# A change to a kernel

A Trainium2 kernel in raw Bass. Each change is traced through the code before it is run; then its result is given, and at the end why.

## The inputs

The reference program's inputs, by name, type and shape:

~~~text
r_x: int32 [16384, 39]
L0_rec_emb_table: float32 [1014000, 64]
L0_rec_lin_table: float32 [1014000, 1]
L0_rec_lin_bias: float32 [1]
L0_rec_sparse_var: float32 [39, 64]
L0_rec_Wt: float32 [39, 64, 64]
L0_rec_bt: float32 [39, 64]
L0_rec_W1: float32 [2496, 400]
L0_rec_b1: float32 [400]
L0_rec_g1: float32 [400]
L0_rec_be1: float32 [400]
L0_rec_W2: float32 [400, 400]
L0_rec_b2: float32 [400]
L0_rec_g2: float32 [400]
L0_rec_be2: float32 [400]
L0_rec_W3: float32 [400, 400]
L0_rec_b3: float32 [400]
L0_rec_g3: float32 [400]
L0_rec_be3: float32 [400]
L0_rec_Wout: float32 [400, 1]
L0_rec_bout: float32 [1]
~~~

## The kernel

This version passes the check below. Lines that stand in the diff are not repeated here, as marked.

~~~python
import concourse.bass as bass
from concourse import mybir
from contextlib import ExitStack
F32 = mybir.dt.float32
I32 = mybir.dt.int32
U8 = mybir.dt.uint8
ALU = mybir.AluOpType
ACT = mybir.ActivationFunctionType
AX = mybir.AxisListType
P = 128
F = 39
E = 64
EW = E + 1
H = 400
LAYERS = 3
H1 = H + E
H2 = H1 + 1
PAIRS = 20
FP = 2 * PAIRS
CHUNKS = 5
CP = PAIRS // CHUNKS
CF = 2 * CP
KH = 100
HK = H // KH
# ... lines 25 to 32 stand in the diff
PER_STAGE = BODY // STAGES
STAGE_ROWS = HALF * max(sum(len(fs) for fs in HW_FIELDS[PER_STAGE * s:PER_STAGE * (s + 1)]) for s in range(STAGES))
# ... lines 35 to 56 stand in the diff
            return ctx.enter_context(nc.sbuf_tensor(name, shape, dt))
        def pb(name, shape):
            return ctx.enter_context(nc.psum_tensor(name, shape, F32))
        def sem(name):
# ... lines 61 to 77 stand in the diff
        bt_by_o = sb("bt_by_o", [P, E])
# ... lines 79 to 90 stand in the diff
        out_bias = sb("out_bias", [P, 1])
        xT = sb("xT", [P, 2, CP, P])
        z = sb("z", [P, H2])
        hT = sb("hT", [KH, HK, P])
        parts = sb("parts", [P, 2, PARTS])
        weighed = sb("weighed", [P, PARTS])
        logit = sb("logit", [P, 1])
        logits = sb("logits", [P, TILES])
        probs = sb("probs", [P, TILES])
        x_ps = [pb(f"x_ps{i}", [P, CP, P]) for i in range(2)]
        q_ps = [pb(f"q_ps{i}", [P, CP, P]) for i in range(2)]
        h_ps = [pb(f"h_ps{i}", [P, 512]) for i in range(2)]
        y_ps = pb("y_ps", [P, 512])
        zT_ps = pb("zT_ps", [P, HK, P])
        gram_banks = (q_ps[0].ap(), q_ps[1].ap(), h_ps[0].ap().rearrange("p (j n) -> p j n", j=CP),
                      h_ps[1].ap().rearrange("p (j n) -> p j n", j=CP),
                      y_ps.ap().rearrange("p (j n) -> p j n", j=CP))
# ... lines 108 to 114 stand in the diff
        rest_idx_in = sem("rest_idx_in")
        gate_in = sem("gate_in")
        w1_in = [sem(f"w1_in{c}") for c in range(CHUNKS)]
        wt_in = sem("wt_in")
        w23_in = sem("w23_in")
        affine_in = sem("affine_in")
# ... lines 121 to 132 stand in the diff
        bt_ready = sem("bt_ready")
        gram_done = sem("gram_done")
        gram_gated = sem("gram_gated")
        gram_transposed = sem("gram_transposed")
        gram_ready = sem("gram_ready")
        setup_step = sem("setup_step")
        gather_ready = sem("gather_ready")
        gathers_begun = sem("gathers_begun")
        fetches_begun = sem("fetches_begun")
        rows_transposed = sem("rows_transposed")
        xT_ready = sem("xT_ready")
        lin_summed = sem("lin_summed")
        chunk_multiplied = sem("chunk_multiplied")
        q_summed = sem("q_summed")
        z_scaled = sem("z_scaled")
        z_ready = sem("z_ready")
        sum_squared = sem("sum_squared")
        z_transposed = sem("z_transposed")
        hT_ready = sem("hT_ready")
        y_ready = sem("y_ready")
        mlp_ready = sem("mlp_ready")
        logit_ready = sem("logit_ready")
        logit_stored = sem("logit_stored")
# ... lines 156 to 162 stand in the diff
            blocks = -(-n // REGS)
            for b in range(blocks):
# ... lines 165 to 171 stand in the diff
                    first = eng.snap(reg, donate=True, min_val=0, max_val=HW_BYTES - ROW_BYTES)
                    eng.dma_start(rows[p:p + 1, u % 2, f // 2, col:col + EW].bitcast(U8),
                                  hw_bytes[f][bass.ds(first, ROW_BYTES)].unsqueeze(0)).then_inc(hw_rows_in[u], 16)
        def fetch_bodies(eng, name, q):
            for s in range(STAGES):
                load_stage(eng, q, 0, s)
            with eng.Fori(0, BODIES - 1) as i:
                for s in range(STAGES):
                    eng.wait_ge(stage_in[q][s], i * 16 + 16)
                    eng.sem_inc(fetches_begun, 1)
# ... lines 182 to 192 stand in the diff
        block = ctx.enter_context(nc.Block())
        @block.sync
# ... lines 195 to 200 stand in the diff
            for c in range(CHUNKS):
# ... lines 202 to 209 stand in the diff
            sp.wait_ge(stored, 16)
        @block.gpsimd
        def _(pool):
            def gather(u, c, last=False):
                slot = u % 2
                landed = last_rows_in[u] if c == CHUNKS - 1 else rows_in[slot][c]
                for f in fields_of(c):
                    if f in hw_fields(u, last):
                        continue
                    pool.indirect_dma_start(
                        rows[:, slot, f // 2, f % 2 * EW:(f % 2 + 1) * EW], None, table,
                        bass.IndirectOffsetOnAxis(ap=index[:, slot, f:f + 1], axis=0),
                    ).then_inc(landed, 16)
            with pool.Fori(0, BODIES - 1) as i:
                for u in range(BODY):
                    for c in range(CHUNKS):
                        pool.wait_ge(gather_ready, i * (BODY * CHUNKS) + (u * CHUNKS + c + 1))
                        pool.sem_inc(gathers_begun, 1)
                        gather(u, c)
            for u in range(BODY):
                for c in range(CHUNKS):
                    pool.wait_ge(gather_ready, (BODIES - 1) * (BODY * CHUNKS) + (u * CHUNKS + c + 1))
                    gather(u, c, last=True)
        @block.tensor
        def _(pe):
            def transpose_rows(body, u, c):
                slot = u % 2
                if c == CHUNKS - 1:
                    last = u in GATHERED_LAST and isinstance(body, int) and body == BODIES - 1
                    if not last:
                        pe.wait_ge(hw_rows_in[u], (body + 1) * (16 * P * len(HW_FIELDS[u])))
                    pe.wait_ge(last_rows_in[u], (body + 1) * (16 * (len(fields_of(c)) - len(HW_FIELDS[u])))
                               + (16 * len(HW_FIELDS[u]) if last else 0))
# ... lines 243 to 249 stand in the diff
            def multiply(t, slot, c, first=False):
                buf = (slot * CHUNKS + c) % 2
# ... lines 252 to 257 stand in the diff
                                     start=(k == 0), stop=(k == PAIRS - 1))
                    last = nc.tensor.matmul(q_ps[buf][:, j, :], xT[:, buf, j, :],
                                            wt_sb[:, k, :], start=True, stop=True)
                last.then_inc(chunk_multiplied, 1)
            def transpose_z(t, layer):
                pe.wait_ge(z_ready, t * LAYERS + layer + 1)
                for j in range(HK):
                    last = nc.tensor.transpose(zT_ps[0:KH, j, :], z[:, KH * j:KH * (j + 1)], identity)
                last.then_inc(z_transposed, 1)
            def hidden(t, layer):
                pe.wait_ge(hT_ready, t * 2 + layer + 1)
                for j in range(HK):
                    last = nc.tensor.matmul(y_ps[:, 0:H], hT[:, j, :], w23_sb[:, layer, j, :],
                                            start=(j == 0), stop=(j == HK - 1))
                last.then_inc(y_ready, 1)
            def tile(body, u):
                t, slot = body * BODY + u, u % 2
                transpose_rows(body, u, 0)
                multiply(t, slot, 0)
                transpose_rows(body, u, 1)
                transpose_z(t - 1, 0)
                multiply(t, slot, 1)
                transpose_rows(body, u, 2)
                hidden(t - 1, 0)
                multiply(t, slot, 2)
                transpose_rows(body, u, 3)
                transpose_z(t - 1, 1)
                multiply(t, slot, 3)
                transpose_rows(body, u, 4)
                hidden(t - 1, 1)
                multiply(t, slot, 4)
            def warm(n):
                for _ in range(n):
                    nc.tensor.matmul(x_ps[0][:, 0, :], identity, identity, start=True, stop=True)
            def last_tile(body, u):
                t, slot = body * BODY + u, u % 2
                transpose_rows(body, u, 0)
                multiply(t, slot, 0)
                transpose_z(t - 1, 0)
                transpose_rows(body, u, 1)
                hidden(t - 1, 0)
                multiply(t, slot, 1)
                transpose_rows(body, u, 2)
                transpose_z(t - 1, 1)
                multiply(t, slot, 2)
                hidden(t - 1, 1)
                transpose_rows(body, u, 3)
                multiply(t, slot, 3)
                transpose_rows(body, u, 4)
                multiply(t, slot, 4)
                warm(WARM_AFFINE)
                transpose_z(t, 0)
                warm(WARM_RELU)
                hidden(t, 0)
                warm(WARM_AFFINE)
                transpose_z(t, 1)
                warm(WARM_RELU)
                hidden(t, 1)
            def gram():
                pe.wait_ge(wt_in, 32)
                for c in range(CHUNKS):
                    for j in range(CP):
                        k = CP * c + j
                        nc.tensor.matmul(gram_banks[c][:, j, :], wt_sb[:, k, :], wt_sb[:, k, :], start=True, stop=True)
                        last = nc.tensor.matmul(zT_ps[:, 0, k:k + 1], wt_sb[:, k, :], bt_col_sb[:, k:k + 1],
                                                start=True, stop=True)
                last.then_inc(gram_done, 1)
                pe.wait_ge(bt_ready, 3)
                nc.tensor.matmul(zT_ps[:, 1, 0:E], ones[:, :], bt_by_o[:, :], start=True, stop=True)
                nc.tensor.matmul(zT_ps[:, 2, 0:1], ones[:, :], bt_norm[:, :], start=True, stop=True).then_inc(gram_done, 1)
# ... lines 328 to 343 stand in the diff
                for u in range(1, BODY):
                    tile(i, u)
                tile(i + 1, 0)
            for u in range(1, BODY - 1):
                tile(BODIES - 1, u)
            last_tile(BODIES - 1, BODY - 1)
        @block.vector
        def _(dve):
# ... lines 352 to 368 stand in the diff
                src = (t + 2) * F + fs[0]
                dve.wait_ge(q_summed, t * CHUNKS + c + 1)
                dve.wait_ge(lin_summed, t * CHUNKS + c + 1)
                nc.vector.tensor_tensor(index[:, slot, fs[0]:fs[-1] + 1], rx_sb[:, bass.ds(src, len(fs))],
                                        offsets[:, fs[0]:fs[-1] + 1], ALU.add).then_inc(gather_ready, 1)
            def leave(t, slot, c):
                sum_q(t, slot, c)
                sum_lin(t, slot, c)
                next_index(t, slot, c)
            def affine(t, layer, ps, width, to):
                nc.vector.tensor_tensor(ps, ps, scale_sb[:, layer, 0:width], ALU.mult).then_inc(z_scaled, 1)
                dve.wait_ge(z_scaled, t * LAYERS + layer + 1)
                nc.vector.tensor_tensor(to, ps, shift_sb[:, layer, 0:width], ALU.add).then_inc(z_ready, 1)
            def affine_1(t, slot):
                affine(t, 0, h_ps[slot][:, 0:H2], H2, z[:, :])
                dve.wait_ge(z_ready, t * LAYERS + 1)
                nc.vector.scalar_tensor_tensor(z[:, H:H1], z[:, H:H1], 1.0, z[:, H:H1], ALU.mult, ALU.mult,
                                               accum_out=parts[:, slot, SSQ:SSQ + 1]).then_inc(sum_squared, 1)
            def affine_2(t):
                dve.wait_ge(y_ready, t * 2 + 1)
                affine(t, 1, y_ps[:, 0:H], H, z[:, 0:H])
            def relu(t, layer):
                dve.wait_ge(z_transposed, t * 2 + layer + 1)
                nc.vector.tensor_scalar(hT[:, :, :], zT_ps[0:KH, :, :], 0.0, None, ALU.max).then_inc(hT_ready, 1)
            def finish(t, slot):
                dve.wait_ge(y_ready, t * 2 + 2)
                affine(t, 2, y_ps[:, 0:H], H, y_ps[:, 0:H])
                dve.wait_ge(z_ready, t * LAYERS + 3)
                nc.vector.scalar_tensor_tensor(y_ps[:, 0:H], y_ps[:, 0:H], 0.0, wout_sb[:, :], ALU.max, ALU.mult,
                                               accum_out=parts[:, slot, MLP:MLP + 1]).then_inc(mlp_ready, 1)
# ... lines 399 to 423 stand in the diff
                affine_1(t, slot)
                leave(t, slot, CHUNKS - 1)
                relu(t, 0)
# ... lines 427 to 448 stand in the diff
                                    offsets[:, :].unsqueeze(1).to_broadcast([P, 2, F]),
                                    ALU.add).then_inc(gather_ready, 2 * CHUNKS)
# ... lines 451 to 457 stand in the diff
            nc.vector.memset(shift_sb[:, 0, H1:H2], 0.0)
            nc.vector.memset(ones[:, :], 1.0).then_inc(bt_ready, 1)
            dve.wait_ge(const_in, 16)
            dve.wait_ge(wt_in, 32)
            nc.vector.tensor_reduce(bt_sum[:, :], bt_col_sb[:, :], AX.X, ALU.add).then_inc(setup_step, 1)
            nc.vector.scalar_tensor_tensor(bt_square[:, :], bt_col_sb[:, :], 1.0, bt_col_sb[:, :], ALU.mult, ALU.mult,
                                           accum_out=bt_norm[:, :]).then_inc(bt_ready, 1)
            nc.vector.tensor_tensor(bt_by_o[:, :], identity[:, 0:E], identity[:, E:2 * E], ALU.add).then_inc(setup_step, 1)
            dve.wait_ge(setup_step, 2)
            nc.vector.tensor_tensor(bt_by_o[:, :], bt_by_o[:, :], bt_sum[:, :].to_broadcast([P, E]),
                                    ALU.mult).then_inc(bt_ready, 1)
            dve.wait_ge(gate_sig_done, 1)
            nc.vector.scalar_tensor_tensor(gate_sb[:, :], gate_sig[:, :], 0.001, gate_sig[:, :],
                                           ALU.is_gt, ALU.mult).then_inc(gate_done, 1)
# ... lines 472 to 479 stand in the diff
                nc.vector.tensor_copy(wt_sb[:, CP * c:CP * (c + 1), :], gram_banks[c]).then_inc(gram_ready, 1)
            nc.vector.tensor_scalar(w1_sb[:, :, H1:H2], zT_ps[:, 0, 0:PAIRS].unsqueeze(2), 2.0, None,
                                    ALU.mult).then_inc(gram_ready, 1)
# ... lines 483 to 495 stand in the diff
                                    ALU.add).then_inc(setup_step, 1)
            dve.wait_ge(setup_step, 7)
            nc.vector.scalar_tensor_tensor(out_bias[:, :], zT_ps[:, 2, 0:1], -0.5, bias_sum[:, :], ALU.mult,
# ... lines 499 to 523 stand in the diff
            fetch_bodies(act, "act", ACT_Q)
            act.wait_ge(logit_stored, TILES)
            nc.scalar.activation(probs[:, :], logits[:, :], ACT.Sigmoid, bias=out_bias[:, :]).then_inc(probs_ready, 1)
def kernel(r_x, L0_rec_emb_table, L0_rec_lin_table, L0_rec_lin_bias, L0_rec_sparse_var, L0_rec_Wt, L0_rec_bt,
           L0_rec_W1, L0_rec_b1, L0_rec_g1, L0_rec_be1, L0_rec_W2, L0_rec_b2, L0_rec_g2, L0_rec_be2,
           L0_rec_W3, L0_rec_b3, L0_rec_g3, L0_rec_be3, L0_rec_Wout, L0_rec_bout):
    import numpy as np
    import concourse.bacc as bacc
    from concourse.bass_utils import run_bass_kernel_spmd
    asnp = np.asarray
    B = r_x.shape[0]
    V = L0_rec_emb_table.shape[0]
    emb = asnp(L0_rec_emb_table).reshape(F, V // F, E)
    lin = asnp(L0_rec_lin_table).reshape(F, V // F, 1)
    table = np.empty((F, V // F, EW), np.float32)
    table[0::2, :, 0:1], table[0::2, :, 1:] = lin[0::2], emb[0::2]
    table[1::2, :, :E], table[1::2, :, E:] = emb[1::2], lin[1::2]
    table = table.reshape(V, EW)
    consts = np.zeros((P, C_END), np.float32)
    consts[:, C_ID:C_ID + P] = np.eye(P, dtype=np.float32)
    consts[:, C_COEF + LIN:C_COEF + LIN + CHUNKS] = 1.0
# ... lines 545 to 562 stand in the diff
    bodies = B // P // BODY
    tiles = asnp(r_x).reshape(2, HALF, bodies, BODY, F)
    rx_hw = np.zeros((bodies + 1, 2, STAGES, STAGE_ROWS), np.int32)
    for u, fs in enumerate(HW_FIELDS):
# ... lines 567 to 580 stand in the diff
        "bt_col": bt.reshape(PAIRS, P).T,
        "w2": asnp(L0_rec_W2),
        "w3": asnp(L0_rec_W3),
        "gain": np.stack([asnp(L0_rec_g1), asnp(L0_rec_g2), asnp(L0_rec_g3)]),
        "bias": np.stack([asnp(L0_rec_b1), asnp(L0_rec_b2), asnp(L0_rec_b3)]),
        "beta": np.stack([asnp(L0_rec_be1), asnp(L0_rec_be2), asnp(L0_rec_be3)]),
        "wout": asnp(L0_rec_Wout).reshape(-1),
        "scalars": np.concatenate([asnp(L0_rec_lin_bias), asnp(L0_rec_bout)]),
    }
    arrays = {n: np.ascontiguousarray(a) for n, a in arrays.items()}
    nc = bacc.Bacc("TRN2", target_bir_lowering=False, num_devices=1)
# ... lines 592 to 598 stand in the diff
~~~

## The check

Each version is built for the chip and then run in the instruction-level simulator with its race detector on. The run must end, and the outputs must be finite and agree with the reference within bounds. A version can fail by a data race, a semaphore race, a deadlock, NaN or inf, wrong values, a read of memory that it has not written, or a refusal by the build. The simulator fills memory that was never written with NaN and refuses most reads of bytes that still belong to an earlier tile. The race detector takes semaphore waits and drains, with what follows from them, as order. Queue order serves between TensorE's matmuls and transposes, except in the row-tile case below; on another engine it does not order a compute instruction's write after an earlier compute instruction's read, whatever the distance. It also counts as data races, when nothing orders them, two engines on one PSUM bank and 32-partition quadrant, reads included; two matmuls from different row tiles of one tiling mode into one bank and quadrant; and two Pool instructions in which different Q7 cores both read or both write the same 16 partitions, the cores being counted from each operand's start partition. A wait on an engine's compute instruction covers its earlier compute instructions. Most reads of SBUF or PSUM bytes last written under another tensor's name are refused, padding included.

## Change 1, to the kernel above

~~~diff
--- before.py
+++ after.py
@@ -25,8 +25,9 @@
 BN_INV = 1.0 / (1.0 + 1e-05) ** 0.5
 SP_Q, ACT_Q = 0, 1
 HALF = P // 2
-HW_SHORT = (2, 6, 10, 14, 15)
-HW_FIELDS = tuple((F - 1,) if u in HW_SHORT else (F - 2, F - 1) for u in range(16))
+COL_FIELD = F - 1
+HW_SHORT = (2, 5, 8, 11, 14, 15)
+HW_FIELDS = tuple((F - 2,) if u in HW_SHORT else (F - 3, F - 2) for u in range(16))
 BODY = len(HW_FIELDS)
 GATHERED_LAST = (13, 14, 15)
 STAGES = 4
@@ -35,22 +36,36 @@
 HW_N = 2 * STAGES * STAGE_ROWS
 REGS = 32
 ROW_BYTES = 4 * EW
-LIN, TSQ, SSQ, MLP, PARTS = 0, CHUNKS, 2 * CHUNKS, 2 * CHUNKS + 1, 2 * CHUNKS + 2
-C_ID, C_COEF, C_END = 0, P, P + PARTS
+COL_GROUP = 16
+COL_GROUPS = P // COL_GROUP
+COL_AHEAD = 2
+COL_Y = 512 - H
+LO_PASSES = 2
+LO = LO_PASSES * P
+LIN, TSQ, SSQ, MLP = 0, CHUNKS, 2 * CHUNKS, 2 * CHUNKS + 1
+COL_TSQ, COL_LIN, PARTS = 2 * CHUNKS + 2, 2 * CHUNKS + 3, 2 * CHUNKS + 4
+C_ID, C_COEF, C_LO = 0, P, P + PARTS
+C_HALF = C_LO + LO_PASSES
+C_END = C_HALF + 1
 WARM_AFFINE, WARM_RELU = 6, 3
 def fields_of(c):
-    return range(CF * c, min(CF * (c + 1), F))
+    return range(CF * c, min(CF * (c + 1), COL_FIELD))
+def row_pairs(c):
+    return CP if c < CHUNKS - 1 else CP - 1
 def hw_fields(u, last):
     return () if last and u in GATHERED_LAST else HW_FIELDS[u]
 def stage_at(u):
     return HALF * sum(len(HW_FIELDS[v]) for v in range(u // PER_STAGE * PER_STAGE, u))
-def deepfm_kernel(nc, table, hw_table_37, hw_table_38, rx, rx_hw, field_offsets, consts, gate, w1, wt, bt_col, w2, w3, gain, bias, beta,
-                  wout, scalars, hw_index, out):
+def deepfm_kernel(nc, table, hw_table_36, hw_table_37, col_table, col_lin, rx, rx_hw, rx_col, field_offsets, consts, hi_iota, gate,
+                  w1, wt, bt_col, w2, w3, gain, bias, beta, wout, scalars, hw_index, col_index, col_keys, out):
     TILES = rx.shape[1] // F
     PAIR_LOOPS = (TILES - 2) // 2
     BODIES = TILES // BODY
-    HW_BYTES = hw_table_38.shape[0] * ROW_BYTES
-    assert TILES % BODY == 0 and BODY % 2 == 0 and BODIES >= 2 and rx_hw.shape[0] == BODIES + 1
+    HW_BYTES = hw_table_37.shape[0] * ROW_BYTES
+    COLS = col_table.shape[1]
+    HIS = col_lin.shape[2]
+    HW_WORDS = (BODIES + 1) * HW_N // P
+    assert TILES % BODY == 0 and BODY % 2 == 0 and BODIES >= 2
     ctx = ExitStack()
     with ctx:
         def sb(name, shape, dt=F32):
@@ -61,17 +76,30 @@
             return ctx.enter_context(nc.semaphore(name))
         rx_sb = sb("rx_sb", [P, (TILES + 2) * F], I32)
         index = sb("index", [P, 2, F], I32)
-        rows = sb("rows", [P, 2, PAIRS, 2 * EW])
+        rows = sb("rows", [P, 2, PAIRS - 1, 2 * EW])
         offsets = sb("offsets", [P, F])
         const_sb = sb("const_sb", [P, C_END])
-        hw_offset = sb("hw_offset", [BODIES + 1, HW_N], I32)
-        stage = [[sb(f"stage{q}_{s}", [1, STAGE_ROWS], I32) for s in range(STAGES)] for q in range(2)]
+        hw_offset = sb("hw_offset", [P, HW_WORDS], I32)
+        stages = sb("stages", [2 * STAGES, STAGE_ROWS], I32)
+        stage = [[stages[STAGES * q + s:STAGES * q + s + 1, :] for s in range(STAGES)] for q in range(2)]
+        col_sb = sb("col_sb", [P, COLS])
+        col_lin_sb = sb("col_lin_sb", [P, LO_PASSES, HIS])
+        hi_iota_sb = sb("hi_iota_sb", [P, HIS])
+        col_raw = sb("col_raw", [TILES, P], I32)
+        col_first = sb("col_first", [TILES, P], I32)
+        col_key = sb("col_key", [TILES, 2, P])
+        col_stage = [sb(f"col_stage{s}", [1, P], I32) for s in range(2)]
+        keys = [sb(f"keys{s}", [P, 2, P]) for s in range(2)]
+        one_hot = sb("one_hot", [P, LO_PASSES, P])
+        col_mask = sb("col_mask", [P, P])
+        hi_raw = sb("hi_raw", [P, TILES], I32)
+        hi_all = sb("hi_all", [P, TILES])
+        hi_now = sb("hi_now", [P, 2])
         gate_raw = sb("gate_raw", [P, PAIRS])
         gate_sig = sb("gate_sig", [P, PAIRS])
         gate_sb = sb("gate_sb", [P, PAIRS])
         w1_sb = sb("w1_sb", [P, PAIRS, H2])
         wt_sb = sb("wt_sb", [P, PAIRS, P])
-        gated_gram = sb("gated_gram", [P, PAIRS, P])
         ones = sb("ones", [P, P])
         bt_col_sb = sb("bt_col_sb", [P, PAIRS])
         bt_sum = sb("bt_sum", [P, 1])
@@ -79,12 +107,9 @@
         bt_square = sb("bt_square", [P, PAIRS])
         bt_norm = sb("bt_norm", [P, 1])
         w23_sb = sb("w23_sb", [KH, 2, HK, H])
-        gain_raw = sb("gain_raw", [P, LAYERS, H])
-        bias_raw = sb("bias_raw", [P, LAYERS, H])
         beta_raw = sb("beta_raw", [P, LAYERS, H])
         scale_sb = sb("scale_sb", [P, LAYERS, H2])
         shift_sb = sb("shift_sb", [P, LAYERS, H2])
-        shift_part = sb("shift_part", [P, LAYERS, H])
         wout_sb = sb("wout_sb", [P, H])
         scalars_sb = sb("scalars_sb", [P, 2])
         bias_sum = sb("bias_sum", [P, 1])
@@ -108,7 +133,7 @@
         identity = const_sb[:, C_ID:C_ID + P]
         coefs = const_sb[:, C_COEF:C_COEF + PARTS]
         hw_bytes = {f: one.rearrange("v e -> (v e)").bitcast(U8)
-                    for f, one in ((F - 2, hw_table_37), (F - 1, hw_table_38))}
+                    for f, one in ((F - 3, hw_table_36), (F - 2, hw_table_37))}
         first_idx_in = sem("first_idx_in")
         offsets_in = sem("offsets_in")
         const_in = sem("const_in")
@@ -121,12 +146,26 @@
         out_in = sem("out_in")
         hw_raw_in = sem("hw_raw_in")
         hw_index_out = sem("hw_index_out")
+        col_in = sem("col_in")
+        col_raw_in = sem("col_raw_in")
+        col_keys_out = sem("col_keys_out")
+        col_lin_in = sem("col_lin_in")
+        col_stage_in = [sem(f"col_stage_in{s}") for s in range(2)]
+        keys_in = [sem(f"keys_in{s}") for s in range(2)]
         stage_in = [[sem(f"stage_in{q}_{s}") for s in range(STAGES)] for q in range(2)]
         rows_in = [[sem(f"rows_in{s}_{c}") for c in range(CHUNKS - 1)] for s in range(2)]
         last_rows_in = [sem(f"last_rows_in{u}") for u in range(BODY)]
         hw_rows_in = [sem(f"hw_rows_in{u}") for u in range(BODY)]
         stored = sem("stored")
-        pads_zeroed = sem("pads_zeroed")
+        col_keys_ready = sem("col_keys_ready")
+        col_step = sem("col_step")
+        col_freed = sem("col_freed")
+        one_hot_ready = sem("one_hot_ready")
+        col_mask_ready = sem("col_mask_ready")
+        col_copied = sem("col_copied")
+        col_scaled = sem("col_scaled")
+        hi_copied = sem("hi_copied")
+        col_summed = sem("col_summed")
         hw_index_ready = sem("hw_index_ready")
         gate_sig_done = sem("gate_sig_done")
         gate_done = sem("gate_done")
@@ -156,7 +195,14 @@
         probs_ready = sem("probs_ready")
         def load_stage(eng, q, body, s):
             at = (STAGES * q + s) * STAGE_ROWS
-            eng.dma_start(stage[q][s][0:1, :], hw_index[bass.ds(body, 1), at:at + STAGE_ROWS]).then_inc(stage_in[q][s], 16)
+            eng.dma_start(stage[q][s], hw_index[bass.ds(body, 1), at:at + STAGE_ROWS]).then_inc(stage_in[q][s], 16)
+        def load_columns(eng, q, body, u):
+            if q == SP_Q:
+                t, slot = body * BODY + u, u % 2
+                eng.wait_ge(col_freed, t + 1)
+                eng.dma_start(col_stage[slot][0:1, :], col_index[bass.ds(t, 1), :]).then_inc(col_stage_in[slot], 16)
+                eng.dma_start(keys[slot][:, :, :].rearrange("p k s -> p (k s)"),
+                              col_keys[bass.ds(t, 1), :].to_broadcast([P, 2 * P])).then_inc(keys_in[slot], 16)
         def fetch_tile(eng, name, q, u):
             fs = HW_FIELDS[u]
             n = HALF * len(fs)
@@ -165,7 +211,7 @@
                 js = range(n * b // blocks, n * (b + 1) // blocks)
                 at = stage_at(u) + js[0]
                 regs = [eng.alloc_register(f"{name}_{u}_{j}") for j in js]
-                eng.load(regs, stage[q][u // PER_STAGE][0:1, at:at + len(js)])
+                eng.load(regs, stage[q][u // PER_STAGE][:, at:at + len(js)])
                 for j, reg in zip(js, regs):
                     f, p = fs[j // HALF], q * HALF + j % HALF
                     col = f % 2 * EW
@@ -182,11 +228,13 @@
                     for u in range(PER_STAGE * s, PER_STAGE * (s + 1)):
                         eng.wait_ge(gather_ready, i * (BODY * CHUNKS) + (u + 1) * CHUNKS)
                         eng.sem_inc(fetches_begun, 1)
+                        load_columns(eng, q, i, u)
                         fetch_tile(eng, name, q, u)
                     load_stage(eng, q, i + 1, s)
             for s in range(STAGES):
                 eng.wait_ge(stage_in[q][s], 16 * BODIES)
                 for u in range(PER_STAGE * s, PER_STAGE * (s + 1)):
+                    load_columns(eng, q, BODIES - 1, u)
                     if hw_fields(u, True):
                         eng.wait_ge(gather_ready, (BODIES - 1) * (BODY * CHUNKS) + (u + 1) * CHUNKS)
                         fetch_tile(eng, f"{name}_last", q, u)
@@ -195,6 +243,7 @@
         def _(sp):
             sp.dma_start(rx_sb[:, 0:2 * F], rx[:, 0:2 * F]).then_inc(first_idx_in, 16)
             sp.dma_start(hw_offset[:, :], rx_hw).then_inc(hw_raw_in, 16)
+            sp.dma_start(col_raw[:, :], rx_col).then_inc(col_raw_in, 16)
             sp.dma_start(gate_raw[:, :], gate).then_inc(gate_in, 16)
             sp.dma_start(wt_sb[:, :, :], wt).then_inc(wt_in, 16)
             sp.dma_start(bt_col_sb[:, :], bt_col).then_inc(wt_in, 16)
@@ -202,8 +251,12 @@
                 sp.dma_start(w1_sb[:, CP * c:CP * (c + 1), 0:H1], w1[:, CP * c:CP * (c + 1), :]).then_inc(w1_in[c], 16)
             sp.dma_start(rx_sb[:, 2 * F:TILES * F], rx[:, 2 * F:TILES * F]).then_inc(rest_idx_in, 16)
             sp.wait_ge(hw_index_ready, 1)
-            sp.dma_start(hw_index, hw_offset[:, :]).then_inc(hw_index_out, 16)
+            sp.dma_start(hw_index.rearrange("b n -> (b n)").rearrange("(p w) -> p w", p=P), hw_offset[:, :]).then_inc(hw_index_out, 16)
+            sp.wait_ge(col_keys_ready, 4)
+            sp.dma_start(col_index, col_first[:, :]).then_inc(col_keys_out, 16)
+            sp.dma_start(col_keys, col_key[:, :, :].rearrange("t k s -> t (k s)")).then_inc(col_keys_out, 16)
             sp.wait_ge(hw_index_out, 16)
+            sp.wait_ge(col_keys_out, 32)
             fetch_bodies(sp, "sp", SP_Q)
             sp.wait_ge(probs_ready, 1)
             sp.dma_start(out.rearrange("(p t) -> p t", t=TILES), probs[:, :]).then_inc(stored, 16)
@@ -243,7 +296,9 @@
                 else:
                     pe.wait_ge(rows_in[slot][c], body * (16 * CF * BODY // 2) + (u // 2 + 1) * (16 * CF))
                 bank = x_ps[(slot * CHUNKS + c) % 2]
-                for j in range(CP):
+                if c == 1 and not (isinstance(body, int) and body == 0 and u == 0):
+                    pe.wait_ge(col_summed, (body * BODY + u) * 2)
+                for j in range(row_pairs(c)):
                     k = CP * c + j
                     last = nc.tensor.transpose(bank[:, j, :], rows[:, slot, k, 1:1 + 2 * E], identity)
                 last.then_inc(rows_transposed, 1)
@@ -252,6 +307,12 @@
                 pe.wait_ge(xT_ready, t * CHUNKS + c + 1)
                 if not (first and c < 2):
                     pe.wait_ge(q_summed, t * CHUNKS + c - 1)
+                if c == CHUNKS - 1:
+                    pe.wait_ge(one_hot_ready, (t + 1) * LO_PASSES)
+                    for n in range(LO_PASSES):
+                        nc.tensor.matmul(x_ps[buf][:, CP - 1, 0:HIS], one_hot[:, n, :], col_lin_sb[:, n, :],
+                                         start=(n == 0), stop=(n == LO_PASSES - 1))
+                    pe.wait_ge(col_scaled, (t + 1) * 2)
                 for j in range(CP):
                     k = CP * c + j
                     nc.tensor.matmul(h_ps[slot][:, 0:H2], xT[:, buf, j, :], w1_sb[:, k, :],
@@ -328,16 +389,17 @@
                 for c in range(CHUNKS):
                     pe.wait_ge(gram_gated, c + 1)
                     for j in range(CP):
-                        last = nc.tensor.transpose(gram_banks[c][:, j, :], gated_gram[:, CP * c + j, :], identity)
+                        last = nc.tensor.transpose(gram_banks[c][:, j, :], wt_sb[:, CP * c + j, :], identity)
                     last.then_inc(gram_transposed, 1)
             pe.wait_ge(const_in, 16)
             gram()
-            pe.wait_ge(pads_zeroed, 1)
             for c in range(CHUNKS):
                 transpose_rows(0, 0, c)
                 if c == 0:
                     pe.wait_ge(gram_ready, 1 + CHUNKS)
                 pe.wait_ge(w1_in[c], 16)
+                if c == CHUNKS - 1:
+                    pe.wait_ge(col_lin_in, 16)
                 multiply(0, 0, c, first=True)
             pe.wait_ge(w23_in, 32)
             with pe.Fori(0, BODIES - 1) as i:
@@ -352,17 +414,56 @@
             def scale_x(t, slot, c):
                 buf = (slot * CHUNKS + c) % 2
                 dve.wait_ge(rows_transposed, t * CHUNKS + c + 1)
-                g = gate_sb[:, CP * c:CP * (c + 1)].unsqueeze(2).to_broadcast([P, CP, P])
-                nc.vector.tensor_tensor(xT[:, buf, :, :], x_ps[buf][:, :, :], g, ALU.mult).then_inc(xT_ready, 1)
+                n = row_pairs(c)
+                g = gate_sb[:, CP * c:CP * c + n].unsqueeze(2).to_broadcast([P, n, P])
+                nc.vector.tensor_tensor(xT[:, buf, 0:n, :], x_ps[buf][:, 0:n, :], g, ALU.mult).then_inc(xT_ready, 1)
+            def copy_columns(name, nth, slot, g):
+                if g == 0:
+                    dve.wait_ge(col_stage_in[slot], nth * 16 + 16)
+                ss = range(COL_GROUP * g, COL_GROUP * (g + 1))
+                regs = [dve.alloc_register(f"{name}_{s}") for s in ss]
+                dve.load(regs, col_stage[slot][0:1, ss[0]:ss[-1] + 1])
+                for s, reg in zip(ss, regs):
+                    at = dve.snap(reg, donate=True, min_val=0, max_val=COLS - 1)
+                    to = y_ps[:, H + s:H + s + 1] if s < COL_Y else h_ps[0][:, H2 + s - COL_Y:H2 + s - COL_Y + 1]
+                    last = nc.vector.tensor_copy(to, col_sb[:, bass.ds(at, 1)])
+                last.then_inc(col_copied, 1)
+            def match_keys(t, nth, slot):
+                dve.wait_ge(keys_in[slot], nth * 16 + 16)
+                for n in range(LO_PASSES):
+                    nc.vector.tensor_scalar(one_hot[:, n, :], keys[slot][:, 0, :], const_sb[:, C_LO + n:C_LO + n + 1], None,
+                                            ALU.is_equal).then_inc(one_hot_ready, 1)
+                nc.vector.tensor_scalar(col_mask[:, :], keys[slot][:, 1, :], const_sb[:, C_HALF:C_HALF + 1],
+                                        gate_sb[:, PAIRS - 1:PAIRS], ALU.is_equal, ALU.mult).then_inc(col_mask_ready, 1)
+                nc.vector.tensor_copy(hi_now[:, slot:slot + 1], hi_all[:, bass.ds(t, 1)]).then_inc(hi_copied, 1)
+            def scale_columns(t, slot):
+                buf = (slot * CHUNKS + CHUNKS - 1) % 2
+                dve.wait_ge(col_copied, (t + 1) * COL_GROUPS)
+                dve.wait_ge(col_mask_ready, t + 1)
+                nc.vector.tensor_tensor(xT[:, buf, CP - 1, 0:COL_Y], y_ps[:, H:H + COL_Y], col_mask[:, 0:COL_Y],
+                                        ALU.mult).then_inc(col_scaled, 1)
+                nc.vector.tensor_tensor(xT[:, buf, CP - 1, COL_Y:P], h_ps[0][:, H2:H2 + P - COL_Y], col_mask[:, COL_Y:P],
+                                        ALU.mult).then_inc(col_scaled, 1)
+                dve.wait_ge(col_scaled, (t + 1) * 2)
+                dve.sem_inc(col_freed, 1)
             def sum_q(t, slot, c):
                 buf = (slot * CHUNKS + c) % 2
                 dve.wait_ge(chunk_multiplied, t * CHUNKS + c + 1)
-                nc.vector.scalar_tensor_tensor(q_ps[buf][:, :, :], q_ps[buf][:, :, :], 1.0,
-                                               rows[:, slot, CP * c:CP * (c + 1), 1:1 + 2 * E], ALU.mult, ALU.mult,
+                n = row_pairs(c)
+                nc.vector.scalar_tensor_tensor(q_ps[buf][:, 0:n, :], q_ps[buf][:, 0:n, :], 1.0,
+                                               rows[:, slot, CP * c:CP * c + n, 1:1 + 2 * E], ALU.mult, ALU.mult,
                                                accum_out=parts[:, slot, TSQ + c:TSQ + c + 1]).then_inc(q_summed, 1)
+                if c == CHUNKS - 1:
+                    nc.vector.scalar_tensor_tensor(q_ps[buf][:, CP - 1, 0:E], q_ps[buf][:, CP - 1, 0:E], 1.0,
+                                                   q_ps[buf][:, CP - 1, 0:E], ALU.mult, ALU.mult,
+                                                   accum_out=parts[:, slot, COL_TSQ:COL_TSQ + 1]).then_inc(col_summed, 1)
+                    dve.wait_ge(hi_copied, t + 1)
+                    nc.vector.scalar_tensor_tensor(x_ps[buf][:, CP - 1, 0:HIS], hi_iota_sb[:, :], hi_now[:, slot:slot + 1],
+                                                   x_ps[buf][:, CP - 1, 0:HIS], ALU.is_equal, ALU.mult,
+                                                   accum_out=parts[:, slot, COL_LIN:COL_LIN + 1]).then_inc(col_summed, 1)
             def sum_lin(t, slot, c):
                 nc.vector.tensor_reduce(parts[:, slot, LIN + c:LIN + c + 1],
-                                        rows[:, slot, CP * c:CP * (c + 1), 0:2 * EW:2 * EW - 1],
+                                        rows[:, slot, CP * c:CP * c + row_pairs(c), 0:2 * EW:2 * EW - 1],
                                         AX.XY, ALU.add).then_inc(lin_summed, 1)
             def next_index(t, slot, c):
                 fs = fields_of(c)
@@ -399,25 +500,35 @@
                 dve.wait_ge(q_summed, (t + 1) * CHUNKS)
                 dve.wait_ge(lin_summed, (t + 1) * CHUNKS)
                 dve.wait_ge(sum_squared, t + 1)
+                dve.wait_ge(col_summed, (t + 1) * 2)
                 dve.wait_ge(mlp_ready, t + 1)
                 nc.vector.scalar_tensor_tensor(weighed[:, :], parts[:, slot, :], 1.0, coefs, ALU.mult, ALU.mult,
                                                accum_out=logit[:, :]).then_inc(logit_ready, 1)
                 dve.wait_ge(logit_ready, t + 1)
                 nc.vector.tensor_tensor(logits[:, bass.ds(t, 1)], logit[:, :], z[:, H1:H2], ALU.add).then_inc(logit_stored, 1)
             def last_tile(t, slot):
+                nth = t // 2
                 scale_x(t, slot, 0)
                 leave(t - 1, 1 - slot, CHUNKS - 1)
                 affine_1(t - 1, 1 - slot)
+                copy_columns("last2", nth, slot, 2)
                 relu(t - 1, 0)
+                copy_columns("last3", nth, slot, 3)
                 scale_x(t, slot, 1)
                 leave(t, slot, 0)
                 affine_2(t - 1)
+                copy_columns("last4", nth, slot, 4)
                 scale_x(t, slot, 2)
                 leave(t, slot, 1)
+                match_keys(t, nth, slot)
                 relu(t - 1, 1)
+                copy_columns("last5", nth, slot, 5)
                 scale_x(t, slot, 3)
                 leave(t, slot, 2)
+                copy_columns("last6", nth, slot, 6)
                 finish(t - 1, 1 - slot)
+                copy_columns("last7", nth, slot, 7)
+                scale_columns(t, slot)
                 scale_x(t, slot, 4)
                 leave(t, slot, 3)
                 dve.wait_ge(chunk_multiplied, (t + 1) * CHUNKS)
@@ -427,22 +538,33 @@
                 affine_2(t)
                 relu(t, 1)
                 finish(t, slot)
-            def tile(t, slot):
+            def tile(t, nth, slot, next_nth):
+                name = f"col{slot}"
                 scale_x(t, slot, 0)
                 leave(t - 1, 1 - slot, CHUNKS - 1)
                 affine_1(t - 1, 1 - slot)
+                copy_columns(name + "c", nth, slot, 2)
                 scale_x(t, slot, 1)
                 leave(t, slot, 0)
+                match_keys(t, nth, slot)
                 relu(t - 1, 0)
+                copy_columns(name + "d", nth, slot, 3)
                 scale_x(t, slot, 2)
                 leave(t, slot, 1)
+                copy_columns(name + "e", nth, slot, 4)
                 affine_2(t - 1)
+                copy_columns(name + "f", nth, slot, 5)
                 scale_x(t, slot, 3)
                 leave(t, slot, 2)
+                copy_columns(name + "g", nth, slot, 6)
                 relu(t - 1, 1)
+                copy_columns(name + "h", nth, slot, 7)
+                scale_columns(t, slot)
                 scale_x(t, slot, 4)
                 leave(t, slot, 3)
+                copy_columns(name + "a", next_nth, 1 - slot, 0)
                 finish(t - 1, 1 - slot)
+                copy_columns(name + "b", next_nth, 1 - slot, 1)
             dve.wait_ge(first_idx_in, 16)
             dve.wait_ge(offsets_in, 16)
             nc.vector.tensor_tensor(index[:, :, :], rx_sb[:, 0:2 * F].rearrange("p (s f) -> p s f", s=2),
@@ -451,7 +573,16 @@
             dve.wait_ge(hw_raw_in, 16)
             nc.vector.tensor_scalar(hw_offset[:, :], hw_offset[:, :], float(ROW_BYTES), None,
                                     ALU.mult).then_inc(hw_index_ready, 1)
-            nc.vector.memset(rows[:, :, PAIRS - 1, EW:2 * EW], 0.0).then_inc(pads_zeroed, 1)
+            dve.wait_ge(col_raw_in, 16)
+            nc.vector.tensor_scalar(col_first[:, :], col_raw[:, :], LO - 1, None, ALU.bitwise_and).then_inc(col_step, 1)
+            nc.vector.tensor_scalar(col_key[:, 1, :], col_raw[:, :], float(COLS), None,
+                                    ALU.is_ge).then_inc(col_keys_ready, 1)
+            dve.wait_ge(col_step, 1)
+            nc.vector.tensor_copy(col_key[:, 0, :], col_first[:, :]).then_inc(col_keys_ready, 1)
+            dve.wait_ge(col_keys_ready, 2)
+            nc.vector.scalar_tensor_tensor(col_first[:, :], col_key[:, 1, :], -float(COLS), col_raw[:, :], ALU.mult,
+                                           ALU.add).then_inc(col_keys_ready, 2)
+            dve.sem_inc(col_freed, 2)
             nc.vector.memset(rx_sb[:, TILES * F:(TILES + 2) * F], 0)
             nc.vector.memset(scale_sb[:, 0, H:H1], 1.0)
             nc.vector.memset(scale_sb[:, 0, H1:H2], -0.5)
@@ -472,8 +603,9 @@
             dve.wait_ge(gram_done, 1)
             dve.wait_ge(gate_done, 1)
             for c in range(CHUNKS):
-                g = gate_sb[:, CP * c:CP * (c + 1)].unsqueeze(2).to_broadcast([P, CP, P])
-                nc.vector.tensor_tensor(gated_gram[:, CP * c:CP * (c + 1), :], gram_banks[c], g,
+                n = row_pairs(c)
+                g = gate_sb[:, CP * c:CP * c + n].unsqueeze(2).to_broadcast([P, n, P])
+                nc.vector.tensor_tensor(wt_sb[:, CP * c:CP * c + n, :], gram_banks[c][:, 0:n, :], g,
                                         ALU.mult).then_inc(gram_gated, 1)
             for c in range(CHUNKS):
                 dve.wait_ge(gram_transposed, c + 1)
@@ -483,13 +615,13 @@
             dve.wait_ge(gram_done, 2)
             nc.vector.tensor_copy(shift_sb[:, 0, H:H1], zT_ps[:, 1, 0:E]).then_inc(setup_step, 1)
             dve.wait_ge(affine_in, 48)
-            nc.vector.tensor_scalar(scale_sb[:, :, 0:H], gain_raw[:, :, :], BN_INV, None,
+            nc.vector.tensor_scalar(scale_sb[:, :, 0:H], scale_sb[:, :, 0:H], BN_INV, None,
                                     ALU.mult).then_inc(setup_step, 1)
             dve.wait_ge(setup_step, 4)
-            nc.vector.tensor_tensor(shift_part[:, :, :], bias_raw[:, :, :], scale_sb[:, :, 0:H],
+            nc.vector.tensor_tensor(shift_sb[:, :, 0:H], shift_sb[:, :, 0:H], scale_sb[:, :, 0:H],
                                     ALU.mult).then_inc(setup_step, 1)
             dve.wait_ge(setup_step, 5)
-            nc.vector.tensor_tensor(shift_sb[:, :, 0:H], shift_part[:, :, :], beta_raw[:, :, :],
+            nc.vector.tensor_tensor(shift_sb[:, :, 0:H], shift_sb[:, :, 0:H], beta_raw[:, :, :],
                                     ALU.add).then_inc(setup_step, 1)
             dve.wait_ge(out_in, 32)
             nc.vector.tensor_tensor(bias_sum[:, :], scalars_sb[:, 0:1], scalars_sb[:, 1:2],
@@ -499,25 +631,41 @@
                                            ALU.add).then_inc(setup_step, 1)
             dve.wait_ge(setup_step, 8)
             dve.wait_ge(rest_idx_in, 16)
+            nc.vector.tensor_scalar(hi_raw[:, :], rx_sb[:, COL_FIELD:TILES * F:F], LO.bit_length() - 1, None,
+                                    ALU.arith_shift_right).then_inc(col_step, 1)
+            dve.wait_ge(col_step, 2)
+            nc.vector.tensor_copy(hi_all[:, :], hi_raw[:, :]).then_inc(col_step, 1)
+            dve.wait_ge(col_step, 3)
             for c in range(CHUNKS):
+                if c == CHUNKS - 1:
+                    dve.wait_ge(col_in, 32)
+                    for g in range(COL_GROUPS):
+                        copy_columns(f"first{g}", 0, 0, g)
+                    match_keys(0, 0, 0)
+                    scale_columns(0, 0)
                 scale_x(0, 0, c)
                 if c:
                     leave(0, 0, c - 1)
+            for g in range(COL_AHEAD):
+                copy_columns(f"second{g}", 0, 1, g)
             with dve.Fori(0, PAIR_LOOPS) as i:
-                tile(i * 2 + 1, 1)
-                tile(i * 2 + 2, 0)
+                tile(i * 2 + 1, i, 1, i + 1)
+                tile(i * 2 + 2, i + 1, 0, i + 1)
             last_tile(TILES - 1, 1)
         @block.scalar
         def _(act):
             act.dma_start(offsets[:, :], field_offsets).then_inc(offsets_in, 16)
             act.dma_start(const_sb[:, :], consts).then_inc(const_in, 16)
-            act.dma_start(gain_raw[:, :, :], gain.partition_broadcast(P)).then_inc(affine_in, 16)
-            act.dma_start(bias_raw[:, :, :], bias.partition_broadcast(P)).then_inc(affine_in, 16)
+            act.dma_start(scale_sb[:, :, 0:H], gain.partition_broadcast(P)).then_inc(affine_in, 16)
+            act.dma_start(shift_sb[:, :, 0:H], bias.partition_broadcast(P)).then_inc(affine_in, 16)
             act.dma_start(beta_raw[:, :, :], beta.partition_broadcast(P)).then_inc(affine_in, 16)
             act.dma_start(scalars_sb[:, :], scalars.partition_broadcast(P)).then_inc(out_in, 16)
             act.dma_start(wout_sb[:, :], wout.partition_broadcast(P)).then_inc(out_in, 16)
             act.dma_start(w23_sb[:, 0, :, :], w2.rearrange("(k p) n -> p k n", p=KH)).then_inc(w23_in, 16)
             act.dma_start(w23_sb[:, 1, :, :], w3.rearrange("(k p) n -> p k n", p=KH)).then_inc(w23_in, 16)
+            act.dma_start(col_lin_sb[:, :, :], col_lin).then_inc(col_lin_in, 16)
+            act.dma_start(hi_iota_sb[:, :], hi_iota).then_inc(col_in, 16)
+            act.dma_start(col_sb[:, :], col_table).then_inc(col_in, 16)
             act.wait_ge(gate_in, 16)
             nc.scalar.activation(gate_sig[:, :], gate_raw[:, :], ACT.Sigmoid, scale=15.0).then_inc(gate_sig_done, 1)
             act.wait_ge(hw_index_out, 16)
@@ -545,18 +693,26 @@
     consts[:, C_COEF + TSQ:C_COEF + TSQ + CHUNKS] = -0.5
     consts[:, C_COEF + SSQ] = 0.5
     consts[:, C_COEF + MLP] = 1.0
+    consts[:, C_COEF + COL_TSQ] = -0.5
+    consts[:, C_COEF + COL_LIN] = 1.0
+    for n in range(LO_PASSES):
+        consts[:, C_LO + n] = np.arange(P) + P * n
+    consts[:, C_HALF] = np.arange(P) // E
     gate = np.zeros((FP, E), np.float32)
     gate[:F] = asnp(L0_rec_sparse_var)
+    gate[F:] = gate[F - 1]
     gate = gate.reshape(PAIRS, P).T
     wtT = asnp(L0_rec_Wt).transpose(0, 2, 1)
     w1 = np.zeros((FP * E, H1), np.float32)
     w1[:F * E, :H] = asnp(L0_rec_W1)
     w1[:F * E, H:] = wtT.reshape(F * E, E)
+    w1[F * E:] = w1[(F - 1) * E:F * E]
     w1 = w1.reshape(PAIRS, P, H1).transpose(1, 0, 2)
     wt = np.zeros((PAIRS, P, P), np.float32)
     for f in range(F):
         s = slice((f % 2) * E, (f % 2 + 1) * E)
         wt[f // 2, s, s] = asnp(L0_rec_Wt)[f]
+    wt[PAIRS - 1, :E, E:] = wt[PAIRS - 1, :E, :E]
     wt = wt.transpose(1, 0, 2)
     bt = np.zeros((FP * E,), np.float32)
     bt[:F * E] = asnp(L0_rec_bt).reshape(-1)
@@ -567,14 +723,22 @@
         for n, f in enumerate(fs):
             at = stage_at(u) + HALF * n
             rx_hw[:-1, :, u // PER_STAGE, at:at + HALF] = tiles[:, :, :, u, f].transpose(2, 0, 1)
+    cols = V // F // 2
+    his = -(-(V // F) // LO)
+    col_lin = np.zeros((his * LO,), np.float32)
+    col_lin[:V // F] = lin[COL_FIELD, :, 0]
     arrays = {
         "table": table,
+        "hw_table_36": table[(F - 3) * (V // F):(F - 2) * (V // F)],
         "hw_table_37": table[(F - 2) * (V // F):(F - 1) * (V // F)],
-        "hw_table_38": table[(F - 1) * (V // F):],
+        "col_table": emb[COL_FIELD].reshape(2, cols, E).transpose(0, 2, 1).reshape(P, cols),
+        "col_lin": col_lin.reshape(his, LO_PASSES, P).transpose(2, 1, 0),
         "rx": asnp(r_x).reshape(P, (B // P) * F),
-        "rx_hw": rx_hw.reshape(bodies + 1, HW_N),
+        "rx_hw": rx_hw.reshape(P, (bodies + 1) * HW_N // P),
+        "rx_col": asnp(r_x)[:, COL_FIELD].reshape(P, B // P).T,
         "field_offsets": np.tile(np.arange(F, dtype=np.float32) * (V // F), (P, 1)),
         "consts": consts,
+        "hi_iota": np.tile(np.arange(his, dtype=np.float32), (P, 1)),
         "gate": gate,
         "w1": w1,
         "wt": wt,
@@ -592,7 +756,9 @@
     args = [nc.dram_tensor(n, a.shape, mybir.dt.from_np(a.dtype), kind="ExternalInput").ap()
             for n, a in arrays.items()]
     out = nc.dram_tensor("out", (B,), F32, kind="ExternalOutput").ap()
-    hw_index = nc.dram_tensor("hw_index", arrays["rx_hw"].shape, I32, kind="Internal").ap()
-    deepfm_kernel(nc, *args, hw_index, out)
+    hw_index = nc.dram_tensor("hw_index", (bodies + 1, HW_N), I32, kind="Internal").ap()
+    col_index = nc.dram_tensor("col_index", (B // P, P), I32, kind="Internal").ap()
+    col_keys = nc.dram_tensor("col_keys", (B // P, 2 * P), F32, kind="Internal").ap()
+    deepfm_kernel(nc, *args, hw_index, col_index, col_keys, out)
     r = run_bass_kernel_spmd(nc, [arrays], core_ids=[0])
     return r.results[0]["out"]
~~~

### Trace

1. Hunks in order.
   - Constants: the HWDGE fields move to 36 and 37. Field 38 becomes a "column" field with `COL_GROUP = 16`, `COL_AHEAD = 2`, `COL_Y = 512 - H` and two more `parts` columns. `row_pairs(4)` is 3.
   - Buffers: `rows` has 19 pairs, and `stages` replaces eight tensors. The `col_*`, `keys`, `one_hot` and `hi_*` buffers are new. `gated_gram`, `gain_raw`, `bias_raw`, `shift_part` and the pad memset go.
   - Semaphores: `col_freed`, `col_copied`, `col_scaled`, `col_summed` and others are added.
   - SP: loads and stores of column keys, and `load_columns`.
   - PE: a `col_summed` wait at chunk 1, a one-hot matmul into `x_ps[buf][:, CP - 1]`, and a `col_scaled` wait at chunk 4.
   - DVE: `copy_columns`, `match_keys`, `scale_columns`, two more sums in chunk 4, and in-place gram and affine setup.
   - ACT: DMAs straight into `scale_sb` and `shift_sb`, plus three column loads.
   - Host: duplicated last gate, W1 and Wt rows, and column arrays.

2. Index preparation. `col_raw_in` 16 precedes all three reads of `col_raw`. `bitwise_and` raises `col_step` to 1, and `is_ge` raises `col_keys_ready` to 1. After `wait_ge(col_step, 1)` the copy raises it to 2. The rewrite of `col_first` follows `wait_ge(col_keys_ready, 2)`, so its write comes after the copy's read, and raises the count to 4. SP waits for 4, then for `col_keys_out` 32 before any reload. This chain closes.

3. Can a stage buffer be refilled early? `col_freed` starts at 2, so tiles 0 and 1 load with waits of 1 and 2. Tile 2 waits for 3, which is the increment after `scale_columns(0)`. That increment follows `wait_ge(col_scaled, 2)`, and `scale_columns` has also waited for `col_copied` 8 and `col_mask_ready` 1. The earlier one-hot instructions are covered by the latter. For tile t the same arithmetic gives t+1. The buffers are protected.

4. Setup in place. The gating write of `wt_sb` follows `gram_done` 1, whose matmul is after all reads of `wt_sb` on PE. Pair 19 stays ungated and is then transposed from `wt_sb`. The host sets `wt[19, :E, E:]` to the same block, so after transposition both row halves feed columns 0 to 63. In `q`, columns `0:E` hold the projected vector, which is what COL_TSQ squares. In `affine_in`, 48 covers all three loads; `setup_step` 4 and 5 order the in-place steps.

5. Operands of the new sum: `scalar_tensor_tensor(q_ps[buf][:, CP - 1, 0:E], q_ps[buf][:, CP - 1, 0:E], 1.0, q_ps[buf][:, CP - 1, 0:E], ...)`. Both tensor inputs lie in PSUM. The Trainium skill's PSUM page says a VectorE instruction may take at most one tensor input from PSUM, and that a second is read as zeros with no error. On the chip the squared term would vanish. Whether the builder refuses it, or the simulator models it, is not shown. The COL_LIN sum has one SBUF and one PSUM input and is legal.

6. Column destinations. For s below 112 the copy goes to `y_ps[:, H + s]`, columns 400 to 511. For s from 112 to 127 it goes to `h_ps[0]` at 465 to 480. Both are inside a 2 KiB bank, so bounds hold. Each bank also takes PE matmuls: `y_ps[:, 0:H]` in `hidden`, and `h_ps[slot][:, 0:H2]` in `multiply`. The bytes differ, but the PSUM page says disjoint columns of one bank and quadrant still collide, and the check counts the bank. Is each copy ordered against these matmuls?

7. First tile. DVE in c=3 runs `scale_x(0, 0, 3)`, raising `xT_ready` to 4, then `leave(0, 0, 2)`, raising `q_summed` to 3. PE's `multiply(0, 0, 3)` waits for `xT_ready` 4 and `q_summed` 2, then writes `h_ps[0][:, 0:465]` on all partitions. In c=4 DVE waits for `col_in` 32 and runs groups 0 to 7 before `scale_x(0, 0, 4)` or `leave(0, 0, 3)`. Group 7 writes `h_ps[0]` columns 465 to 480. The wait for `chunk_multiplied` 4 stands in `leave(0, 0, 3)`, after these copies. `col_in` comes from ACT's DMAs and `col_stage_in` from SP's, and neither follows that multiply. Nothing puts the copy after the multiply. In the other direction, PE's first wait tied to the copies is `col_scaled` 2, in chunk 4, after the chunk-3 matmuls. The pair is unordered both ways.

8. Middle trip, slot 0, t=2. DVE issues `scale_x(2,0,3)`, `leave(2,0,2)`, group 6, `relu(1, 1)`, then group 7 into `h_ps[0]`. PE's `multiply(2, 0, 3)` needs only `xT_ready` 14 and `q_summed` 12, both raised before group 7. The same unordered pair recurs.

9. `y_ps` in the loop, t=1. `relu(0, 0)` raises `hT_ready` to 1. PE's `hidden(0, 0)` waits for exactly that and writes `y_ps[:, 0:400]`. DVE next issues group 3, s=48 to 63, into `y_ps` columns 448 to 463. Group 4 also precedes the wait for `y_ready`, in `affine_2`. So both groups are unordered with `hidden` in the same bank. Group 5 comes after `affine_2` and has that wait in front of it.

10. Last tile, slot 1. `copy_columns("last3", ...)` follows `relu(t - 1, 0)` while `hidden(t - 1, 0)` may run, which gives the same collision. Group "last5" follows `relu(t - 1, 1)`, so it meets `hidden(t - 1, 1)` in `y_ps`. Group "last7" writes `h_ps[0]`, while that tile multiplies into `h_ps[1]`.

11. Does the extra use of `x_ps[buf]` add a hazard? At chunk 4 of t=0 buf is 0. The one-hot matmul follows `xT_ready` 5, so `scale_x` has finished reading that bank. The next transposition into bank 0 is tile 1's chunk 1, guarded by `col_summed` 2. Tile 1's chunk 0 uses bank 1. This place closes.

12. Weighing. The PSUM operand pair in step 5 could bring a build refusal or wrong values, but that depends on unseen builder behaviour. The bank conflict of step 7 needs no special schedule, because no semaphore path exists in either direction, and it recurs in steps 8 to 10. The forecast is a data race reported in a PSUM bank, first on `h_ps[0]` between PE's chunk-3 matmuls and DVE's column copies.

Verdict before the run: it fails with a data race (chance of passing: 4 in 100).

### Result

The version was refused by the build.

~~~text
AssertionError: scalar_tensor_tensor: in0 and in1 cannot both be in PSUM; an instruction reads at most one non-scalar input from PSUM (copy one to SBUF first)
  line 652, in _: tile(i * 2 + 1, i, 1, i + 1)
  line 544, in tile: leave(t - 1, 1 - slot, CHUNKS - 1)
  line 476, in leave: sum_q(t, slot, c)
  line 457, in sum_q: nc.vector.scalar_tensor_tensor(q_ps[buf][:, CP - 1, 0:E], q_ps[buf][:, CP - 1, 0:E], 1.0,
~~~

## Trying a fix

Step 5 found the refused pair: line 457 passes `q_ps[buf][:, CP - 1, 0:E]` as both in0 and in1. One factor must come from SBUF. Steps 7 to 10 show the fault behind it, so `copy_columns` needs SBUF too; `beta_raw` is idle after `setup_step` 8.

~~~diff
--- before.py
+++ after.py
@@ -426,5 +426,5 @@
                 for s, reg in zip(ss, regs):
                     at = dve.snap(reg, donate=True, min_val=0, max_val=COLS - 1)
-                    to = y_ps[:, H + s:H + s + 1] if s < COL_Y else h_ps[0][:, H2 + s - COL_Y:H2 + s - COL_Y + 1]
+                    to = beta_raw[:, 0, s:s + 1]
                     last = nc.vector.tensor_copy(to, col_sb[:, bass.ds(at, 1)])
                 last.then_inc(col_copied, 1)
@@ -441,7 +441,7 @@
                 dve.wait_ge(col_copied, (t + 1) * COL_GROUPS)
                 dve.wait_ge(col_mask_ready, t + 1)
-                nc.vector.tensor_tensor(xT[:, buf, CP - 1, 0:COL_Y], y_ps[:, H:H + COL_Y], col_mask[:, 0:COL_Y],
+                nc.vector.tensor_tensor(xT[:, buf, CP - 1, 0:COL_Y], beta_raw[:, 0, 0:COL_Y], col_mask[:, 0:COL_Y],
                                         ALU.mult).then_inc(col_scaled, 1)
-                nc.vector.tensor_tensor(xT[:, buf, CP - 1, COL_Y:P], h_ps[0][:, H2:H2 + P - COL_Y], col_mask[:, COL_Y:P],
+                nc.vector.tensor_tensor(xT[:, buf, CP - 1, COL_Y:P], beta_raw[:, 0, COL_Y:P], col_mask[:, COL_Y:P],
                                         ALU.mult).then_inc(col_scaled, 1)
                 dve.wait_ge(col_scaled, (t + 1) * 2)
@@ -455,8 +455,9 @@
                                                accum_out=parts[:, slot, TSQ + c:TSQ + c + 1]).then_inc(q_summed, 1)
                 if c == CHUNKS - 1:
+                    nc.vector.tensor_copy(beta_raw[:, 1, 0:E], q_ps[buf][:, CP - 1, 0:E]).then_inc(hi_copied, 1)
+                    dve.wait_ge(hi_copied, (t + 1) * 2)
                     nc.vector.scalar_tensor_tensor(q_ps[buf][:, CP - 1, 0:E], q_ps[buf][:, CP - 1, 0:E], 1.0,
-                                                   q_ps[buf][:, CP - 1, 0:E], ALU.mult, ALU.mult,
+                                                   beta_raw[:, 1, 0:E], ALU.mult, ALU.mult,
                                                    accum_out=parts[:, slot, COL_TSQ:COL_TSQ + 1]).then_inc(col_summed, 1)
-                    dve.wait_ge(hi_copied, t + 1)
                     nc.vector.scalar_tensor_tensor(x_ps[buf][:, CP - 1, 0:HIS], hi_iota_sb[:, :], hi_now[:, slot:slot + 1],
                                                    x_ps[buf][:, CP - 1, 0:HIS], ALU.is_equal, ALU.mult,
~~~

The squared sum now has one PSUM operand, and the columns stay out of the matmul banks. `hi_copied` rises twice per tile, so `(t + 1) * 2` covers both copies. `col_scaled` and `col_summed` order the reuse of `beta_raw`, whose setup read ends before `setup_step` 8. No SBUF is added. The remaining risk is a fault elsewhere in this large change that the refusal hid, such as a semaphore race or wrong values. Chance of passing: 72 in 100.

The patched version passed the check.

The run confirms that the build accepts the operands and that the check reports nothing more; the patched version was not run on a chip. The patch cures the refusal and keeps the squared term. The squared sum has one tensor input in PSUM, not one PSUM operand: its output is in PSUM too, which the rule on inputs allows. The column copies, moved in the same try, were not tested alone, so the race of steps 7 to 10 is not proven by a run. `COL_Y` now splits one buffer for no need, and a separate `[P, E]` tensor could hold the copied slice if SBUF has room for it.

## Why change 1 failed

What decides is a rule on operands, which no wait or schedule can satisfy: an instruction reads at most one non-scalar input from PSUM. The build's message states it, and the Trainium skill's PSUM page gives the same limit for VectorE. Before the change, the product in `sum_q` took one tensor input from `q_ps` and the other from `rows`, which is in SBUF, so it kept the rule. The added square has no such partner.

The trace in hindsight. Step 5 found the exact line and the rule, then left the outcome at "Whether the builder refuses it, or the simulator models it, is not shown." Step 12 repeated this and ranked the PSUM race first. But the operands break the rule in every chunk-4 call of `sum_q`, the list of failures names a refusal by the build, and the build comes before any simulation.

The collisions of steps 7 to 10 were never run, since the failing version was not built and the patched version no longer has them: its copies go to `beta_raw[:, 0, s:s + 1]` in SBUF, and `scale_columns` reads that. Step 9 is also incomplete. It omits `copy_columns(name + "a", next_nth, 1 - slot, 0)`, which in the failing version writes `y_ps` columns 400 to 415 before `finish` waits for `y_ready`, while `hidden(t - 1, 1)` may write the same bank. It also omits `scale_columns` in `tile`, which reads `y_ps[:, H:H + COL_Y]` after `relu(t - 1, 1)` and before that wait. Step 7 calls `col_scaled` 2 PE's first wait tied to the copies, but `xT_ready` 5, at the head of `multiply(0, 0, 4)`, already covers them; it too comes after the chunk-3 matmuls, so that pair stays unordered.

To carry over. When a change adds a VectorE instruction with two tensor inputs, or moves an input of one, check the memory of each input. If both are in PSUM, and the instruction is not one of the `MATCH_VALUE_LOAD` pairs that the PSUM page exempts, forecast the build's refusal ahead of any race found in the same version.
